# A change to a kernel

A Trainium2 kernel in raw Bass. Each change is traced through the code before it is run; then its result is given, and at the end why.

## The inputs

From the reference program:

~~~python
kernel_name = 'mk_xattn_ffn_d1_seqx_r8_4ef74f'
~~~

The reference program's inputs, by name, type and shape:

~~~text
x: float32 [32, 128, 128]
ctx_1024: float32 [32, 128, 128]
mask_BxS2_bf1: bool [32, 128]
L0_xattn_Wq: float32 [128, 128]
L0_xattn_Wkv: float32 [256, 128]
L0_xattn_Wc: float32 [128, 128]
L0_ffn_router_w: float32 [8, 128]
L0_ffn_w1: float32 [8, 512, 128]
L0_ffn_b1: float32 [8, 512]
L0_ffn_w2: float32 [8, 128, 512]
L0_ffn_b2: float32 [8, 128]
~~~

## The kernel

This version passes the check below. Parts that the changes do not touch are left out, as marked.

~~~python
from contextlib import ExitStack
import concourse.bass as bass
from concourse import mybir
F32 = mybir.dt.float32
BF16 = mybir.dt.bfloat16
U8 = mybir.dt.uint8
I32 = mybir.dt.int32
U32 = mybir.dt.uint32
ALU = mybir.AluOpType
ACT = mybir.ActivationFunctionType
AX = mybir.AxisListType
P = 128
BATCH, SEQ, D = 32, 128, 128
# ... lines 14 to 18 left out
GT = GB * SEQ
# ... lines 20 to 27 left out
Q_PARTS = (0, 0, 1, 1, 0, 2)
K_PARTS = (0, 1, 0, 1, 2, 0)
SLOTS = 8
SIDE = 6
PART_DMAS = len(Q_PARTS)
UNITS = HEADS // 4
LAG = 3
LAST_SLOT = BATCH + LAG + 1
# ... lines 36 to 45 stand in the diff
REGION_BITS = 13
REGION = 1 << REGION_BITS
IDLE = 8 * REGION - P
ROW = D + 2
TILES = TOKENS * TOPK // P + EXPERTS - 1
SPLIT = 6
FIRST_ROWS = SPLIT * GB * SEQ * TOPK
FIRST = (FIRST_ROWS - EXPERTS * (P - 1)) // P
# ... lines 54 to 57 left out
SEND_TILE = {5: (6, 0), 7: (6, 1), 9: (6, 2), 11: (6, 3), 13: (6, 4), 15: (6, 5), 17: (6, 6), 18: (6, 7),
             20: (7, 0), 21: (7, 1), 22: (7, 2), 24: (7, 3), 25: (7, 4), 26: (7, 5), 28: (7, 6), 29: (7, 7)}
FOUND_TILE = 60
ADD_TILE = 63
TRING = 12
WRING = 6
# ... lines 64 to 70 stand in the diff
TABLE_STEPS = FIRST_STEPS + 32
def bf16_parts(value):
    import numpy as np
    rest, parts = np.float32(value), []
    for _ in range(3):
        bits = np.array(rest, np.float32).view(np.uint32)
        top = np.array((int(bits) & 0xFFFF0000), np.uint32).view(np.float32)
        parts.append(float(top))
        rest = np.float32(rest - top)
    return parts
def xattn_ffn(nc, x, ctx_t, mask, mask_t, wq_t, wkv_t, wc_t, router_t, w1_t, b1, w2_t, b2, out):
    stack = ExitStack()
    with stack:
# ... lines 84 to 105 left out
        stats, stats2 = (sb(name, [P, BATCH, 6]) for name in ("stats", "stats2"))
        rstd, var_eps, qscale, mean_diff, moment_sum, diff_sq = (
            sb(name, [P, BATCH]) for name in ("rstd", "var_eps", "qscale", "mean_diff", "moment_sum", "diff_sq"))
        rstd2, var2, offset, minus_mean, mean_diff2, diff_sq2, moment2 = (
            sb(name, [P, BATCH]) for name in
            ("rstd2", "var2", "offset", "minus_mean", "mean_diff2", "diff_sq2", "moment2"))
        sums2 = sb("sums2", [P, BATCH, 2])
# ... lines 113 to 118 left out
        kpart = [sb(f"kpart{i}", [P, GT], BF16) for i in range(3)]
        krest, qrest = sb("krest", [P, GT]), sb("qrest", [P, GT])
# ... lines 121 to 152 left out
        before = sb("before", [P, P], BF16)
        ones_b = sb("ones_b", [P, P], BF16)
        rows_out = [sb(f"rows_out{i}", [P, GB, TOPK, ROW]) for i in range(RR)]
        normed_t = sb("normed_t", [P, GT])
        logits, masked, tmp8 = (
            [sb(f"{name}{i}", [P, GB, EXPERTS]) for i in range(RR)] for name in ("logits", "masked", "tmp8"))
        chosen = [sb(f"chosen{i}", [P, TOPK, GB, EXPERTS]) for i in range(RR)]
        top = [[sb(f"top{k}_{i}", [P, GB]) for i in range(RR)] for k in range(TOPK)]
        index, gap, ratio = ([sb(f"{name}{i}", [P, GB]) for i in range(RR)] for name in ("index", "gap", "ratio"))
        row_f = [sb(f"row_f{i}", [P, TOPK, GB]) for i in range(RR)]
        row_i = [sb(f"row_i{i}", [P, TOPK, GB], U32) for i in range(RR)]
        picked = sb("picked", [P, BATCH, EXPERTS], BF16)
# ... lines 165 to 171 left out
        def carve(region):
            at = [0]
            def take(words):
                at[0] += words
                assert at[0] <= region.shape[1], (at[0], region.shape)
                return region[:, at[0] - words:at[0]]
# ... lines 178 to 180 left out
        assert 2 * BATCH * D == 2 * (RING - 1) * SW and (SPLIT - 1) % RING == RING - 1
# ... lines 182 to 210 left out
        rank_ps = [tail[:, 2 * SEQ:2 * SEQ + GB * EXPERTS] if r < SPLIT else feed[:, 0:GB * EXPERTS] for r in range(ROUND)]
# ... lines 212 to 239 left out
        ranks_set = sem("ranks_set")
# ... lines 241 to 260 left out
        k_split = sem("k_split")
# ... lines 262 to 265 left out
        shift_split = sem("shift_split")
# ... lines 267 to 271 left out
        attn_copied = sem("attn_copied")
# ... lines 273 to 280 left out
        ln2_moments = sem("ln2_moments")
        ln2_var = sem("ln2_var")
# ... lines 283 to 289 left out
        route_steps = [sem(f"route_steps{i}") for i in range(RR)]
# ... lines 291 to 321 left out
        LN_PARTS = ((0, GB), (GB, 2 * GB), (2 * GB, 4 * GB), (4 * GB, BATCH))
# ... lines 323 to 329 left out
        def routed(eng, r, n):
            eng.wait_ge(route_steps[r % RR], ROUTE_STEPS * (r // RR) + n)
        def batches(r):
            return slice(ROUNDS[r], ROUNDS[r + 1])
        def rows_gone(eng, r):
            eng.wait_ge(rows_sent[r % RR], 16 * TOPK * GB * (r // RR + 1))
        def feeding(s, lag):
            g, off = divmod(s + lag, GB)
            return g if off == 0 and 2 <= g < GROUPS else None
        def routing(s, lag):
            r, off = divmod(s - lag, GB)
            return r if off == 0 and 0 <= r < ROUND - 1 else None
# ... lines 342 to 354 left out
        def terms_to_stack(queue, g):
            for tile, terms in ((kstack[g % RING], key_terms_d), (qstack[g % RING], query_terms_d)):
                src = terms[g].rearrange("h s t -> (h s) t").rearrange("s (o t) -> s o t", o=1)
                queue.dma_start(tile[SIDE::SLOTS], src.to_broadcast([2 * SLOTS, PAIRS, GT])).then_inc(terms_loaded, 16)
        def part_to_stack(queue, g, part, side):
            if side == "k":
                tile, parts, src, landed = kstack[g % RING], K_PARTS, kpart[part], k_loaded
            else:
                tile, parts, src, landed = qstack[g % RING], Q_PARTS, qpart[part], q_loaded
            for slot in range(len(parts)):
                if parts[slot] == part:
                    queue.dma_start(tile[slot::SLOTS], src[:]).then_inc(landed, 16)
        block = stack.enter_context(nc.Block())
        @block.sync
        def _(sp):
# ... lines 370 to 382 left out
            def load_part(g, part, side):
                if side == "k":
                    sp.wait_ge(k_split, 4 * g + (1, 3, 4)[part])
                else:
                    sp.wait_ge(q_split, 4 * g + (1, 3, 4)[part])
                part_to_stack(sp, g, part, side)
# ... lines 389 to 396 left out
            load_part(0, 0, "k")
# ... lines 398 to 400 left out
            load_part(0, 1, "k")
            load_part(0, 2, "k")
# ... lines 403 to 408 left out
            for part in range(3):
                load_part(1, part, "k")
            sp.wait_ge(mask_stored, 16)
            load_ctx(2)
            for part in range(3):
                load_part(1, part, "q")
            sp.dma_start(xs[:, 4 * GB:, :], x[:, 4 * GB:, :]).then_inc(x_loaded[3], 16)
            sp.wait_ge(cleared, RING)
            for s in range(BATCH + 1):
                g = feeding(s, 5)
                if g is not None:
                    load_terms(g)
# ... lines 421 to 435 stand in the diff
                    load_shift(s - 1)
                g = feeding(s, 9)
                if g is not None and g >= RING:
                    sp.wait_ge(v_done, 2 * (g - RING + 1))
                    load_ctx(g)
# ... lines 441 to 449 left out
            def load_tile(t, r, reuse):
# ... lines 451 to 454 left out
                at = sp.value_load(start_of[0:1, t:t + 1], min_val=0, max_val=IDLE)
                sp.dma_start(xg[r], dispatch_d[bass.ds(at, P), :]).then_inc(xg_loaded[r], 16)
                sp.dma_start(w1_ring[t % WRING][:], w1_t.rearrange("p e f -> p (e f)")[:, bass.ds(((at >> REGION_BITS) & (EXPERTS - 1)) * FF, FF)]
                             ).then_inc(w1_loaded[t % WRING], 16)
            def store_pad(e):
                at = sp.value_load(last_row_i[0:1, e:e + 1], min_val=0, max_val=EXPERTS * REGION - P)
                sp.dma_start(dispatch_d[bass.ds(at, P), :], pad_row[:]).then_inc(pads_sent, 16)
            sp.wait_ge(table_steps, FIRST_STEPS)
            for r in range(SPLIT - RR, SPLIT):
# ... lines 464 to 466 left out
            for t in range(AHEAD, TILES):
# ... lines 468 to 473 left out
                if t == FIRST:
                    for r in range(SPLIT, ROUND):
# ... lines 476 to 479 left out
            for g in range(SPLIT):
# ... lines 481 to 484 left out
            for g in range(SPLIT, GROUPS):
# ... lines 486 to 488 left out
            for g in range(SPLIT, GROUPS):
# ... lines 490 to 494 left out
        def _(pool):
# ... lines 496 to 508 left out
            def mask_ctx(g):
# ... lines 510 to 513 left out
                nc.gpsimd.tensor_tensor(ctx_m[g % 2][:], ctx_sb[g % RING][:], kmask[g % RING][:], ALU.mult).then_inc(ctx_masked, 1)
            def query_scale(part):
# ... lines 516 to 521 left out
                nc.gpsimd.tensor_tensor(qscale[:, first:end], rstd[:, first:end], mask_cols[:, first:end],
                                        ALU.mult).then_inc(ln_scale, 1)
            def scale_rows(g):
# ... lines 525 to 529 left out
                nc.gpsimd.tensor_tensor(xq[:], xs[:, part, :], scale, ALU.mult).then_inc(xq_ready, 1)
            def split_low(g, rest, parts, split):
                pool.wait_ge(split, 4 * g + 3)
                nc.gpsimd.tensor_tensor(parts[2][:], rest[:], parts[1][:], ALU.subtract).then_inc(split, 1)
# ... lines 534 to 536 left out
            split_low(0, krest, kpart, k_split)
            mask_ctx(1)
            split_low(0, qrest, qpart, q_split)
# ... lines 540 to 542 left out
            split_low(1, krest, kpart, k_split)
# ... lines 544 to 547 left out
            split_low(1, qrest, qpart, q_split)
# ... lines 549 to 551 left out
            def constants():
# ... lines 553 to 557 left out
                nc.gpsimd.memset(ones_b[:], 1.0).then_inc(ranks_set, 1)
                nc.gpsimd.memset(before[:], 1.0).then_inc(before_set, 1)
                pool.wait_ge(before_set, 1)
                nc.gpsimd.affine_select(out=before[:], in_=before[:], compare_op=ALU.is_gt, fill=0.0, base=0,
                                        pattern=[[1, P]], channel_multiplier=-1).then_inc(ranks_set, 1)
                pool.wait_ge(iotas_made, 5)
            def row_scale(r):
                at = batches(r)
                pool.wait_ge(ln2_var, r + 1)
                nc.gpsimd.tensor_tensor(rstd2[:, at], var2[:, at], minus_half[:].to_broadcast([P, GB]), ALU.pow).then_inc(ln2_rstd, 1)
                nc.gpsimd.tensor_scalar(minus_mean[:, at], sums2[:, at, 0], -0.5, None, ALU.mult).then_inc(ln2_rstd, 1)
                pool.wait_ge(ln2_rstd, 2 * r + 2)
                nc.gpsimd.tensor_tensor(offset[:, at], minus_mean[:, at], rstd2[:, at], ALU.mult).then_inc(offset_made, 1)
            def place_rows(r):
                if r >= RR:
                    rows_gone(pool, r - RR)
                for k in range(TOPK):
                    nc.gpsimd.tensor_copy(rows_out[r % RR][:, 0:GB, k, D + 1].bitcast(I32),
                                          place_i[:, k, batches(r)]).then_inc(rows_placed, 1)
            def copy_rows(r):
                pool.wait_ge(rows_normed, ROUNDS[r + 1])
                rows = rows_out[r % RR]
                nc.gpsimd.tensor_copy(rows[:, 0:GB, 1, 0:D], rows[:, 0:GB, 0, 0:D]).then_inc(rows_copied, 1)
            def send_ready(r):
                routed(pool, r, ROUTE_STEPS)
# ... lines 583 to 585 left out
            def send_row(r, n):
                k, b = divmod(n, GB)
                nc.gpsimd.indirect_dma_start(
                    out=dispatch_d, out_offset=bass.IndirectOffsetOnAxis(ap=row_i[r % RR][:, k, b:b + 1], axis=0),
                    in_=rows_out[r % RR][:, b, k, :], in_offset=None).then_inc(rows_sent[r % RR], 16)
# ... lines 591 to 595 left out
            def top_gap(r):
                i = r % RR
                routed(pool, r, TOP_STEP)
                nc.gpsimd.tensor_tensor(gap[i][:], top[1][i][:], top[0][i][:], ALU.subtract).then_inc(gap_made, 1)
            def last_ratio(r):
                pool.wait_ge(gap_made, r + 1)
                nc.gpsimd.tensor_tensor(ratio[r % RR][:], euler[:].to_broadcast([P, GB]), gap[r % RR][:],
                                        ALU.pow).then_inc(ratio_done, 1)
            def sum_round(r):
                first = ROUNDS[r]
                routed(pool, r, PICKED_STEP)
                if r:
                    pool.wait_ge(carried, r)
                nc.gpsimd.tensor_tensor(pair_sum[:], picked[:, first:first + 2, :], picked[:, first + 2:first + 4, :],
                                        ALU.add).then_inc(summed, 1)
                pool.wait_ge(summed, 2 * r + 1)
                nc.gpsimd.tensor_tensor(round_sum[:], pair_sum[:, 0, :], pair_sum[:, 1, :], ALU.add).then_inc(summed, 1)
                pool.wait_ge(summed, 2 * r + 2)
                nc.gpsimd.tensor_tensor(carry[:, r + 1, :], carry[:, r, :], round_sum[:], ALU.add).then_inc(carried, 1)
            sent = [0] * ROUND
            for s in range(LAST_SLOT + 1):
# ... lines 617 to 622 left out
                r = routing(s, 14)
                if r is not None and r < SPLIT:
                    top_gap(r)
                    sum_round(r)
                g = feeding(s, 7)
                if g is not None:
                    mask_ctx(g)
# ... lines 630 to 639 stand in the diff
                if r is not None:
                    place_rows(r)
                r = routing(s, 12)
                if r is not None:
                    copy_rows(r)
                for r, count in SEND_COUNT.get(s, ()):
# ... lines 646 to 651 left out
                r = routing(s, 9)
                if r is not None:
                    row_scale(r)
            assert sent[:SPLIT] == [GB * TOPK] * SPLIT
# ... lines 656 to 659 left out
            def store_tile(t, r, first=False):
# ... lines 661 to 663 left out
                nc.gpsimd.tensor_tensor(wait_taker[:], zero[:], zero[:], ALU.add).then_inc(wait_taken, 1)
# ... lines 665 to 684 left out
        def _(act):
# ... lines 686 to 689 left out
            def split_k(g, bank):
# ... lines 691 to 693 left out
                nc.scalar.activation(kpart[0][:], bank[:], ACT.Copy).then_inc(k_split, 1)
            def split_k_rest(g):
                act.wait_ge(k_split, 4 * g + 2)
                nc.scalar.activation(kpart[1][:], krest[:], ACT.Copy).then_inc(k_split, 1)
# ... lines 698 to 724 left out
            def copy_attn(n):
# ... lines 726 to 728 left out
                nc.scalar.activation(attn_t[:].rearrange("p c q -> p (c q)"), tail[:, 0:2 * SEQ], ACT.Copy).then_inc(attn_copied, 1)
# ... lines 730 to 741 left out
            def norm_rows(r, half):
# ... lines 743 to 745 left out
                for b in range(2 * half, 2 * half + 2):
                    n = ROUNDS[r] + b
                    nc.scalar.activation(rows_out[r % RR][:, b, 0, 0:D], xs[:, n, :], ACT.Identity, bias=offset[:, n:n + 1],
# ... lines 749 to 755 left out
            def share_ratio(r):
                act.wait_ge(gap_made, r + 1)
                nc.scalar.activation(ratio[r % RR][:, 0:GB], gap[r % RR][:, 0:GB], ACT.Exp).then_inc(ratio_done, 1)
# ... lines 759 to 762 left out
            split_k_rest(0)
# ... lines 764 to 774 left out
            copy_xqt(1, heads)
            split_k(1, tail)
            split_k_rest(1)
            split_q(1, heads)
            split_q_rest(1)
            for s in range(LAST_SLOT + 1):
# ... lines 781 to 786 stand in the diff
                g = feeding(s, 5)
                if g is not None:
                    copy_xqt(g, feed)
                g = feeding(s, 4)
                if g is not None:
                    split_q(g, feed)
                if 0 <= e < BATCH:
                    exp(e, 1)
                if 0 <= a < BATCH:
                    copy_attn(a)
                if 0 < s <= BATCH:
                    copy_shift(s - 1, p if p >= 0 else None)
# ... lines 799 to 805 stand in the diff
                    copy_v(g, half)
                r, half = rows_half(s) or (None, 0)
                if r is not None:
                    copy_normed(r, half)
                if 0 <= e < BATCH:
                    exp(e, 2)
                    exp(e, 3)
                r = routing(s, 10)
                if r is not None:
                    norm_rows(r, 0)
# ... lines 816 to 824 stand in the diff
            norm_rows(7, 1)
            def copy_xg(t, i):
                act.wait_ge(xg_turned, t + 1)
                nc.scalar.activation(xg_t[i], xg_ps[i], ACT.Copy).then_inc(xg_copied, 1)
            def gelu(t, i):
                act.wait_ge(bias_added, t + 1)
# ... lines 831 to 835 left out
            for t in range(TILES):
# ... lines 837 to 845 left out
                if FOUND_TILE <= t < FOUND_TILE + SPLIT:
# ... lines 847 to 852 left out
        def _(pe):
# ... lines 854 to 897 left out
            def turn_shift(n, p):
                pe.wait_ge(shift_split, 2 * (n + 1))
# ... lines 900 to 904 left out
            def attend(n):
                pe.wait_ge(exp_done, UNITS * (n + 1))
                pe.wait_ge(v_copied, 2 * (n // GB + 1))
                if n:
                    pe.wait_ge(attn_copied, n)
# ... lines 910 to 917 left out
            def turn_heads(n):
                pe.wait_ge(attn_copied, n + 1)
# ... lines 920 to 933 left out
            def turn_rows(r, half):
                pe.wait_ge(rows_normed, GB * r + 2 * half + 2)
                for b in range(2):
                    last = nc.tensor.transpose(side[:, b * SEQ:(b + 1) * SEQ], rows_out[r % RR][:, 2 * half + b, 0, 0:D], ident[:])
                last.then_inc(rows_turned, 1)
            def turn_last(r):
                pe.wait_ge(rows_normed, GB * (r + 1))
                routed(pe, r - 1, COPY_STEP)
                for b in range(GB):
                    last = nc.tensor.transpose(heads[:, b * SEQ:(b + 1) * SEQ], rows_out[r % RR][:, b, 0, 0:D], ident[:])
# ... lines 944 to 951 left out
            def rank(r):
                routed(pe, r, PICKED_STEP)
                if r:
                    pe.wait_ge(carried, r)
                nc.tensor.matmul(rank_ps[r], before[:], picked[:, batches(r), :].rearrange("p b e -> p (b e)"),
                                 start=True, stop=False)
                for j in range(1, GB):
                    own = picked[:, ROUNDS[r]:ROUNDS[r + 1] - j, :].rearrange("p b e -> p (b e)")
                    nc.tensor.matmul(rank_ps[r][:, j * EXPERTS:GB * EXPERTS], ones_b[:], own, start=False, stop=False)
                nc.tensor.matmul(rank_ps[r], ones_b[:],
                                 carry[:, r, :].rearrange("p (o e) -> p o e", o=1).to_broadcast([P, GB, EXPERTS]),
                                 start=False, stop=True).then_inc(ranks_done, 1)
            def count_rows(r):
                pe.wait_ge(carried, r + 1)
                routed(pe, r, RANK_STEP)
# ... lines 967 to 984 left out
            for s in range(LAST_SLOT + 1):
# ... lines 986 to 988 left out
                    stack_ready(pe, m // GB)
                if e is not None:
                    pe.wait_ge(shift_loaded[e % 2], 16 * (e // 2 + 1))
                scores(m, e, 0)
                scores(m, e, 1)
# ... lines 994 to 1001 stand in the diff
                    if s == 1:
                        pe.wait_ge(q_split, 2)
                    turn_shift(s - 1, p if p >= 0 else None)
                if 0 <= p < BATCH:
                    turn_y(p)
                g, half = value_half(s) or (None, 0)
                if g is not None:
# ... lines 1009 to 1012 left out
                    elif g >= 3:
                        routed(pe, g - 3, COPY_STEP)
                    project_v(g, half)
                r, half = rows_half(s) or (None, 0)
                if r is not None:
                    if half:
                        routed(pe, r, 1)
                    else:
                        pe.wait_ge(v_copied, 2 * min(r + 3, GROUPS))
# ... lines 1022 to 1027 stand in the diff
                    project_router(r, half)
                if 0 <= a < BATCH:
                    if g is not None:
                        pe.wait_ge(v_copied, 2 * g + (s - 1) % GB + 1)
                    turn_heads(a)
                if 0 <= p < BATCH:
# ... lines 1034 to 1045 stand in the diff
                g = feeding(s, 7)
                if g is not None:
                    pe.wait_ge(q_split, 4 * (g - 1) + 2)
                    project_k(g, feed)
                g = feeding(s, 6)
                if g is not None:
                    pe.wait_ge(k_split, 4 * g + 2)
                    turn_xq(g, feed)
                g = feeding(s, 5)
# ... lines 1055 to 1086 left out
            for t in range(TILES):
# ... lines 1088 to 1092 left out
                if t == 0:
                    pe.wait_ge(table_steps, 1)
                    rank(6)
# ... lines 1096 to 1099 left out
                if t == 13:
                    routed(pe, 6, RANK_STEP)
                    rank(7)
# ... lines 1103 to 1109 left out
        def _(dve):
# ... lines 1111 to 1113 left out
            def row_moments(part):
                at = slice(*LN_PARTS[part])
                dve.wait_ge(ln_stats, at.stop)
                nc.vector.tensor_tensor(mean_diff[:, at], stats[:, at, 1], stats[:, at, 4], ALU.subtract).then_inc(ln_moments, 1)
                nc.vector.tensor_tensor(moment_sum[:, at], stats[:, at, 2], stats[:, at, 5], ALU.add).then_inc(ln_moments, 1)
                dve.wait_ge(ln_moments, 4 * part + 2)
                nc.vector.scalar_tensor_tensor(out=diff_sq[:, at], in0=mean_diff[:, at], scalar=0.25, in1=mean_diff[:, at],
                                               op0=ALU.mult, op1=ALU.mult).then_inc(ln_moments, 1)
                nc.vector.tensor_scalar(moment_sum[:, at], moment_sum[:, at], 1.0 / D, EPS,
                                        ALU.mult, ALU.add).then_inc(ln_moments, 1)
                dve.wait_ge(ln_moments, 4 * part + 4)
                nc.vector.tensor_tensor(var_eps[:, at], moment_sum[:, at], diff_sq[:, at], ALU.add).then_inc(ln_var, 1)
            def split_rest(g, bank, rest, parts, split):
                dve.wait_ge(split, 4 * g + 1)
                nc.vector.tensor_tensor(rest[:], bank[:], parts[0][:], ALU.subtract).then_inc(split, 1)
# ... lines 1129 to 1131 left out
                if u == 0:
                    dve.wait_ge(shift_cleared, 2)
                    if n >= 2:
                        dve.wait_ge(shift_turned, n - 1)
                nc.vector.tensor_reduce(shift4[n % 2][:, hp, 0, 4 * m:4 * m + 4], smax[hp][:], AX.X, ALU.max,
                                        negate=True).then_inc(max_taken, 1)
# ... lines 1138 to 1148 stand in the diff
            def normalise(n):
                dve.wait_ge(denom_done, n + 1)
                if n:
                    dve.wait_ge(yt_done, n)
                nc.vector.tensor_tensor(y[:], heads_ps[:, :, 0:HD],
                                        denom[:].rearrange("p (h o) -> p h o", o=1).to_broadcast([P, HEADS, HD]),
                                        ALU.mult).then_inc(y_ready, 1)
            def residual(n):
                dve.wait_ge(proj_done, n + 1)
                nc.vector.tensor_tensor(xs[:, n, :], xs[:, n, :], prep[:, 0:D], ALU.add).then_inc(resid_done, 1)
            def row_stats2(n):
                dve.wait_ge(resid_done, n + 1)
                nc.vector.bn_stats(stats2[:, n, :], xs[:, n, :]).then_inc(ln2_stats, 1)
# ... lines 1162 to 1169 stand in the diff
                nc.vector.scalar_tensor_tensor(out=diff_sq2[:, at], in0=mean_diff2[:, at], scalar=0.25, in1=mean_diff2[:, at],
# ... lines 1171 to 1177 stand in the diff
            def copy_logits(r, half):
                dve.wait_ge(logits_done, 2 * r + half + 1)
                nc.vector.tensor_copy(logits[r % RR][:, 2 * half:2 * half + 2, :], logits_ps[0]).then_inc(route_steps[r % RR], 1)
            def copy_last_logits(r):
                dve.wait_ge(logits_done, 2 * r + 1)
                for half in range(2):
                    nc.vector.tensor_copy(logits[r % RR][:, 2 * half:2 * half + 2, :],
                                          logits_ps[1][:, 2 * half:2 * half + 2, :]).then_inc(route_steps[r % RR], 1)
            def top_first(r):
                i = r % RR
                routed(dve, r, COPY_STEP)
                nc.vector.tensor_reduce(top[0][i][:], logits[i][:], AX.X, ALU.max).then_inc(route_steps[i], 1)
# ... lines 1190 to 1196 stand in the diff
                nc.vector.scalar_tensor_tensor(out=tmp8[i][:], in0=tmp8[i][:], scalar=-float(EXPERTS), in1=ids,
                                               op0=ALU.mult, op1=ALU.add).then_inc(route_steps[i], 1)
            def choose_number(r, k):
                i = r % RR
                routed(dve, r, (5, 11)[k])
                nc.vector.tensor_reduce(index[i][:], tmp8[i][:], AX.X, ALU.min).then_inc(route_steps[i], 1)
            def choose(r, k):
                i = r % RR
                routed(dve, r, (6, 12)[k])
                nc.vector.scalar_tensor_tensor(out=chosen[i][:, k], in0=ids, scalar=-float(EXPERTS), in1=wide(index[i]),
                                               op0=ALU.add, op1=ALU.is_equal).then_inc(route_steps[i], 1)
            def mask_first(r):
                i = r % RR
                routed(dve, r, 7)
                nc.vector.scalar_tensor_tensor(out=masked[i][:], in0=chosen[i][:, 0], scalar=-3.0e38, in1=logits[i][:],
                                               op0=ALU.mult, op1=ALU.add).then_inc(route_steps[i], 1)
            def top_second(r):
                i = r % RR
                routed(dve, r, 8)
                nc.vector.tensor_reduce(top[1][i][:], masked[i][:], AX.X, ALU.max).then_inc(route_steps[i], 1)
# ... lines 1217 to 1224 stand in the diff
                                        first_row[:].rearrange("p (o e) -> p o e", o=1).to_broadcast([P, GB, EXPERTS]),
                                        ALU.add).then_inc(route_steps[r % RR], 1)
            def chosen_ranks(r):
# ... lines 1228 to 1241 stand in the diff
                dve.wait_ge(ratio_done, r + 1)
# ... lines 1243 to 1257 stand in the diff
                ins.then_inc(mask_prep, 1)
            def cast_kmask(g):
                ctx_ready(dve, g)
                nc.vector.tensor_copy(kmask[g][:], kmask8[g][:]).then_inc(kmask_cast, 1)
            nc.vector.memset(key_terms[:, 0:5:2, :], 1.0).then_inc(terms_cleared, 1)
            nc.vector.memset(key_terms[:, 6:8, :], 0.0).then_inc(terms_cleared, 1)
# ... lines 1264 to 1268 left out
            step(nc.vector.tensor_scalar(mask_cols[:], mask_cols8[:], float(HD) ** -0.5, None, ALU.mult))
            cast_kmask(0)
            dve.wait_ge(kmask_cast, 1)
            nc.vector.tensor_tensor(ctx_m[0][:], ctx_sb[0][:], kmask[0][:], ALU.mult).then_inc(ctx_masked, 1)
# ... lines 1273 to 1277 left out
            for s in range(3):
                step(nc.vector.tensor_scalar(key_terms[:, 2 * s + 1, :], mask_rows[:], -neg[s], neg[s], ALU.mult, ALU.add))
                step(nc.vector.tensor_copy(query_terms[:, 2 * s + 1, :], mask_rows[:]))
            assert steps[0] == MASK_STEPS
            split_rest(0, feed, krest, kpart, k_split)
# ... lines 1283 to 1287 left out
            split_rest(1, tail, krest, kpart, k_split)
# ... lines 1289 to 1298 left out
            def tiles_of(rows, limits, to):
# ... lines 1300 to 1302 left out
                link(nc.vector.tensor_reduce(to, over, AX.X, ALU.add))
            def run_sum(n, hops, start=0):
                if start == 0:
                    link(nc.vector.tensor_copy(ends[0][:, 0:n], seg_tiles[:, 0:n]))
                for i, hop in enumerate(hops, start):
                    a, b = ends[i % 2], ends[(i + 1) % 2]
                    link(nc.vector.tensor_copy(b[:, 0:hop], a[:, 0:hop]))
                    link(nc.vector.tensor_tensor(b[:, hop:n], a[:, hop:n], a[:, 0:n - hop], ALU.add))
# ... lines 1311 to 1318 left out
            def weigh_passed(first, count, n, step):
                link(nc.vector.tensor_tensor(cells(passed2, first, count, n), cells(passed, first, count, n),
                                             over_tiles(step, count, n), ALU.mult))
            def add_passed(first, count, n, to):
                link(nc.vector.tensor_reduce(to[:, first:first + count], cells(passed2, first, count, n), AX.X, ALU.add))
# ... lines 1324 to 1327 left out
            def first_table():
                last = run_sum(EXPERTS, (1, 2, 4))
                link(nc.vector.tensor_scalar(seg_step[:, 0:EXPERTS], seg_tiles[:, 0:EXPERTS], -float(P), float(REGION),
                                             ALU.mult, ALU.add))
                at = slice(0, FIRST)
                mark_passed(0, FIRST, EXPERTS, last)
                link(nc.vector.tensor_reduce(expert_f[:, at], cells(passed, 0, FIRST, EXPERTS), AX.X, ALU.add))
                link(nc.vector.tensor_copy(expert_of[:, at], expert_f[:, at]))
                weigh_passed(0, FIRST, EXPERTS, seg_step)
                add_passed(0, FIRST, EXPERTS, tile_f[0])
                link(nc.vector.scalar_tensor_tensor(out=tile_f[1][:, at], in0=tile_no[:, at], scalar=float(P), in1=tile_f[0][:, at],
                                                    op0=ALU.mult, op1=ALU.add))
                link(nc.vector.tensor_copy(start_of[:, at], tile_f[1][:, at]))
# ... lines 1341 to 1344 left out
            def last_counts():
                dve.wait_ge(total_done, 2)
                link(nc.vector.tensor_tensor(last_row[:], total_ps, first_row[:], ALU.add))
# ... lines 1348 to 1352 left out
            def segments():
                link(nc.vector.tensor_tensor(seg_tiles[:, EXPERTS:], reach[:, EXPERTS:], reach[:, 0:2 * EXPERTS], ALU.subtract))
                link(nc.vector.scalar_tensor_tensor(
# ... lines 1356 to 1358 left out
                    op0=ALU.mult, op1=ALU.add))
            def segment_steps():
                link(nc.vector.tensor_tensor(seg_step, seg_row[:, 1:], seg_row[:, 0:SEGS], ALU.subtract))
                link(nc.vector.scalar_tensor_tensor(out=seg_step, in0=seg_tiles, scalar=-float(P), in1=seg_step,
                                                    op0=ALU.mult, op1=ALU.add))
            def later_starts():
                at = slice(FIRST, TILES)
                link(nc.vector.scalar_tensor_tensor(out=tile_f[1][:, at], in0=tile_no[:, at], scalar=float(P), in1=tile_f[0][:, at],
                                                    op0=ALU.mult, op1=ALU.add))
                link(nc.vector.tensor_scalar(tile_f[0][:, at], tile_f[1][:, at], float(IDLE), None, ALU.min))
                link(nc.vector.tensor_copy(start_of[:, at], tile_f[0][:, at]))
# ... lines 1370 to 1373 left out
            for s in range(LAST_SLOT + 1):
# ... lines 1375 to 1383 left out
                    const(nc.vector.memset(carry[:, 0, :], 0.0))
                    const(nc.vector.memset(pad_row[:], 0.0))
                    const(nc.vector.memset(pad_row[:, D + 1:D + 2].bitcast(I32), DROPPED))
                    assert consts[0] == PAD_CONSTS
                tops = routing(s, 13)
                ranked = routing(s, 14)
# ... lines 1390 to 1397 stand in the diff
                    take_max(m, 1)
                r = routing(s, 9)
                if r is not None:
                    moments2_sums(r)
                g = feeding(s, 6)
                if g is not None:
                    split_rest(g, feed, krest, kpart, k_split)
                g = feeding(s, 4)
                if g is not None:
                    split_rest(g, feed, qrest, qpart, q_split)
                if tops is not None:
                    choose_number(tops, 0)
                    choose(tops, 0)
# ... lines 1411 to 1418 stand in the diff
                if r is not None:
                    moments2_var(r)
# ... lines 1421 to 1428 stand in the diff
                if tops is not None:
                    choose(tops, 1)
                if ranked is not None and ranked < SPLIT:
                    share_first(ranked)
                if m < BATCH:
# ... lines 1434 to 1438 left out
                if tops is not None:
                    pick(tops)
                if ranked is not None and ranked < SPLIT:
                    share_second(ranked)
                if 0 <= a < BATCH:
                    normalise(a)
                r, half = rows_half(s) or (None, 0)
                if r is not None:
                    copy_logits(r, half)
                if 0 <= p < BATCH:
                    residual(p)
# ... lines 1450 to 1457 stand in the diff
                    const(nc.vector.tensor_scalar(tile_full, tile_lim, float(P - 1), None, ALU.add))
                    const(nc.vector.tensor_copy(tile_no, tile_no_i[:]))
                    const(nc.vector.tensor_copy(seg_row[:, 0:EXPERTS], first_row[0:1, :]))
                    const(nc.vector.memset(seg_row[:, SEGS:SEGS + 1], float(EXPERTS * REGION)))
                    const(nc.vector.memset(seg_expert, 1.0))
# ... lines 1463 to 1494 left out
            def add_bias(t, i, e):
# ... lines 1496 to 1499 left out
                nc.vector.tensor_tensor(biased[i].rearrange("p (c t) -> p c t", c=FC),
                                        up_ps[i].rearrange("p (c t) -> p c t", c=FC), bias, ALU.add).then_inc(bias_added, 1)
            def sum_y(t, i, e):
                dve.wait_ge(down_done, t + 1)
                if t >= 2:
                    dve.wait_ge(y_gated, t - 1)
# ... lines 1506 to 1521 stand in the diff
                if t == 5:
                    mark_equal(7, 0)
                    mark_number(7, 0)
                if t == 6:
                    choose_number(7, 0)
# ... lines 1527 to 1531 left out
                    mark_equal(7, 1)
                    mark_number(7, 1)
                if t == 9:
                    choose_number(7, 1)
                    choose(7, 1)
                if t == 10:
# ... lines 1538 to 1554 stand in the diff
                    all_tiles()
                if t == 21:
                    segments()
                if t == 22:
                    segment_steps()
                if t == 23:
# ... lines 1561 to 1577 left out
                if ADD_TILE <= t < ADD_TILE + SPLIT:
                    add_found(t - ADD_TILE)
            def add_found(g):
                part = slice(GB * g, GB * (g + 1))
                dve.wait_ge(found_loaded[g], 32)
                for k in range(TOPK):
                    nc.vector.tensor_tensor(xs[:, part, :], xs[:, part, :], found[k][:, part, :], ALU.add).then_inc(found_added, 1)
# ... lines 1585 to 1595 left out
            for g in range(SPLIT, GROUPS):
# ... lines 1597 to 1631 left out
~~~

## The check

Each version is built for the chip and then run in the instruction-level simulator with its race detector on. The run must end, and the outputs must be finite and agree with the reference within bounds. A version can fail by a data race, a semaphore race, a deadlock, NaN or inf, wrong values, a read of memory that it has not written, or a refusal by the build. The simulator fills memory that was never written with NaN and refuses most reads of bytes that still belong to an earlier tile.

## Change 1, to the kernel above

~~~diff
--- before.py
+++ after.py
@@ -36,10 +36,11 @@
 ROUNDS = (0, 4, 8, 12, 16, 20, 24, 28, 32)
 ROUND = len(ROUNDS) - 1
 RR = 3
-SEND_COUNT = {34: ((5, 2),), 35: ((5, 3),), 36: ((5, 3),)}
+SEND_COUNT = {35: ((5, 3),), 36: ((5, 3),)}
 for _r in range(5):
-    for _s, _count in ((14, 1), (15, 3), (16, 2), (17, 2)):
-        SEND_COUNT[4 * _r + _s] = ((_r, _count),)
+    for _s in range(15, 19):
+        SEND_COUNT[4 * _r + _s] = ((_r, 2),)
+SEND_COUNT[34] = ((4, 2), (5, 2))
 RING = 3
 TOKENS = BATCH * SEQ
 TOPK = 2
@@ -64,7 +65,7 @@
 AHEAD = 2
 DROPPED = 2 * TOKENS + 1
 VW = 16
-COPY_STEP, TOP_STEP, PICKED_STEP, RANK_STEP, ROUTE_STEPS = 2, 9, 14, 15, 21
+COPY_STEP, TOP_STEP, PICKED_STEP, RANK_STEP, ROUTE_STEPS = 2, 9, 14, 18, 21
 PAD_CONSTS = 5
 FIRST_STEPS = 18
 PADS_STEP = FIRST_STEPS + 5
@@ -421,15 +422,13 @@
                     load_part(g, 0, "k")
                 g = feeding(s, 4)
                 if g is not None:
+                    load_part(g, 1, "k")
                     load_part(g, 0, "q")
                 g = feeding(s, 3)
                 if g is not None:
-                    load_part(g, 1, "k")
+                    load_part(g, 2, "k")
                     load_part(g, 1, "q")
                 g = feeding(s, 2)
-                if g is not None:
-                    load_part(g, 2, "k")
-                g = feeding(s, 1)
                 if g is not None:
                     load_part(g, 2, "q")
                 if s:
@@ -630,10 +629,10 @@
                 g = feeding(s, 6)
                 if g is not None:
                     scale_rows(g)
+                g = feeding(s, 4)
+                if g is not None:
+                    split_low(g, krest, kpart, k_split)
                 g = feeding(s, 3)
-                if g is not None:
-                    split_low(g, krest, kpart, k_split)
-                g = feeding(s, 2)
                 if g is not None:
                     split_low(g, qrest, qpart, q_split)
                 r = routing(s, 10)
@@ -781,6 +780,8 @@
                 e, a, p = s - LAG, s - LAG - 1, s - LAG - 2
                 if 0 <= e < BATCH:
                     exp(e, 0)
+                if s == 34:
+                    share_ratio(SPLIT - 1)
                 g = feeding(s, 6)
                 if g is not None:
                     split_k(g, feed)
@@ -799,7 +800,7 @@
                 if 0 <= p < BATCH:
                     copy_yt(p)
                 r = routing(s, 14)
-                if r is not None and r < SPLIT:
+                if r is not None and r < SPLIT - 1:
                     share_ratio(r)
                 g, half = value_half(s) or (None, 0)
                 if g is not None:
@@ -816,9 +817,11 @@
                 r = routing(s, 11)
                 if r is not None:
                     norm_rows(r, 1)
+                g = feeding(s, 5)
+                if g is not None:
+                    split_k_rest(g)
                 g = feeding(s, 4)
                 if g is not None:
-                    split_k_rest(g)
                     split_q_rest(g)
             share_ratio(6)
             norm_rows(7, 0)
@@ -994,8 +997,8 @@
                 if 0 <= a < BATCH:
                     if a == 0:
                         pe.wait_ge(k_split, 6)
-                    r = routing(s, 14)
-                    if r is not None:
+                    r = routing(s, 15)
+                    if r is not None and r < SPLIT:
                         routed(pe, r, RANK_STEP)
                     attend(a)
                 if 0 < s <= BATCH:
@@ -1022,6 +1025,12 @@
                     turn_rows(r, half)
                 scores(m, e, 2)
                 scores(m, e, 3)
+                ranked = SPLIT - 1 if s == 33 else routing(s, 14)
+                if ranked is not None and (ranked < SPLIT - 1 or s == 33):
+                    if ranked == 0:
+                        pe.wait_ge(ranks_set, 2)
+                    pe.wait_ge(attn_copied, a + 1)
+                    rank(ranked)
                 if r is not None:
                     if r == 0 and half == 0:
                         pe.wait_ge(router_loaded, 16)
@@ -1034,12 +1043,6 @@
                     if p == 0:
                         pe.wait_ge(out_weights_loaded, 16)
                     project_y(p)
-                r = routing(s, 13)
-                if r is not None and r < SPLIT:
-                    if r == 0:
-                        pe.wait_ge(ranks_set, 2)
-                    pe.wait_ge(attn_copied, a + 1)
-                    rank(r)
                 if s == 34:
                     pe.wait_ge(q_split, 4 * (GROUPS - 1) + 2)
                     count_rows(SPLIT - 1)
@@ -1138,11 +1141,13 @@
             def split_high(n):
                 whole, high = shift4[n % 2], high4[n % 2]
                 dve.wait_ge(max_taken, UNITS * (n + 1))
-                nc.vector.tensor_tensor(whole[:, :, 1, :], whole[:, :, 0, :], high[:, :, 0, :], ALU.subtract).then_inc(shift_split, 1)
+                nc.vector.scalar_tensor_tensor(out=whole[:, :, 1, :], in0=whole[:, :, 0, :], scalar=1.0, in1=high[:, :, 0, :],
+                                               op0=ALU.mult, op1=ALU.subtract).then_inc(shift_split, 1)
             def split_rest_of(n):
                 whole, high = shift4[n % 2], high4[n % 2]
                 dve.wait_ge(shift_split, 2 * n + 1)
-                nc.vector.tensor_tensor(whole[:, :, 2, :], whole[:, :, 1, :], high[:, :, 1, :], ALU.subtract).then_inc(shift_split, 1)
+                nc.vector.scalar_tensor_tensor(out=whole[:, :, 2, :], in0=whole[:, :, 1, :], scalar=1.0, in1=high[:, :, 1, :],
+                                               op0=ALU.mult, op1=ALU.subtract).then_inc(shift_split, 1)
             def take_denoms(n):
                 dve.wait_ge(heads_done, n + 1)
                 nc.vector.reciprocal(denom[:], heads_ps[:, :, HD]).then_inc(denom_done, 1)
@@ -1162,8 +1167,10 @@
             def moments2_sums(r):
                 at = batches(r)
                 dve.wait_ge(ln2_stats, at.stop)
-                nc.vector.tensor_tensor(sums2[:, at, :], stats2[:, at, 1:3], stats2[:, at, 4:6], ALU.add).then_inc(ln2_moments, 1)
-                nc.vector.tensor_tensor(mean_diff2[:, at], stats2[:, at, 1], stats2[:, at, 4], ALU.subtract).then_inc(ln2_moments, 1)
+                nc.vector.scalar_tensor_tensor(out=sums2[:, at, :], in0=stats2[:, at, 1:3], scalar=1.0, in1=stats2[:, at, 4:6],
+                                               op0=ALU.mult, op1=ALU.add).then_inc(ln2_moments, 1)
+                nc.vector.scalar_tensor_tensor(out=mean_diff2[:, at], in0=stats2[:, at, 1], scalar=1.0, in1=stats2[:, at, 4],
+                                               op0=ALU.mult, op1=ALU.subtract).then_inc(ln2_moments, 1)
             def moments2_var(r):
                 at = batches(r)
                 dve.wait_ge(ln2_moments, 4 * r + 2)
@@ -1171,7 +1178,8 @@
                                                op0=ALU.mult, op1=ALU.mult).then_inc(ln2_moments, 1)
                 nc.vector.tensor_scalar(moment2[:, at], sums2[:, at, 1], 1.0 / D, EPS, ALU.mult, ALU.add).then_inc(ln2_moments, 1)
                 dve.wait_ge(ln2_moments, 4 * r + 4)
-                nc.vector.tensor_tensor(var2[:, at], moment2[:, at], diff_sq2[:, at], ALU.add).then_inc(ln2_var, 1)
+                nc.vector.scalar_tensor_tensor(out=var2[:, at], in0=moment2[:, at], scalar=1.0, in1=diff_sq2[:, at],
+                                               op0=ALU.mult, op1=ALU.add).then_inc(ln2_var, 1)
             ids = iota8[:].rearrange("p (o e) -> p o e", o=1).to_broadcast([P, GB, EXPERTS])
             def wide(t):
                 return t[:].rearrange("p (b o) -> p b o", o=1).to_broadcast([P, GB, EXPERTS])
@@ -1190,7 +1198,8 @@
             def mark_equal(r, k):
                 i, src = r % RR, (logits, masked)[k]
                 routed(dve, r, (3, 9)[k])
-                nc.vector.tensor_tensor(tmp8[i][:], src[i][:], wide(top[k][i]), ALU.is_equal).then_inc(route_steps[i], 1)
+                nc.vector.scalar_tensor_tensor(out=tmp8[i][:], in0=src[i][:], scalar=0.0, in1=wide(top[k][i]),
+                                               op0=ALU.add, op1=ALU.is_equal).then_inc(route_steps[i], 1)
             def mark_number(r, k):
                 i = r % RR
                 routed(dve, r, (4, 10)[k])
@@ -1217,8 +1226,8 @@
             def pick(r):
                 i = r % RR
                 routed(dve, r, PICKED_STEP - 1)
-                nc.vector.tensor_tensor(picked[:, batches(r), :], chosen[i][:, 0], chosen[i][:, 1],
-                                        ALU.add).then_inc(route_steps[i], 1)
+                nc.vector.scalar_tensor_tensor(out=picked[:, batches(r), :], in0=chosen[i][:, 0], scalar=1.0, in1=chosen[i][:, 1],
+                                               op0=ALU.mult, op1=ALU.add).then_inc(route_steps[i], 1)
             def row_ranks(r):
                 dve.wait_ge(ranks_done, r + 1)
                 nc.vector.tensor_tensor(tmp8[r % RR][:], rank_ps[r].rearrange("p (b e) -> p b e", b=GB),
@@ -1228,14 +1237,15 @@
                 i = r % RR
                 routed(dve, r, RANK_STEP)
                 ranks = tmp8[i][:].rearrange("p (o b) e -> p o b e", o=1).to_broadcast([P, TOPK, GB, EXPERTS])
-                nc.vector.tensor_tensor(chosen[i][:], chosen[i][:], ranks, ALU.mult).then_inc(route_steps[i], 1)
+                nc.vector.scalar_tensor_tensor(out=chosen[i][:], in0=chosen[i][:], scalar=1.0, in1=ranks,
+                                               op0=ALU.mult, op1=ALU.mult).then_inc(route_steps[i], 1)
             def row_numbers(r):
                 i = r % RR
-                routed(dve, r, 16)
+                routed(dve, r, 19)
                 nc.vector.tensor_reduce(row_f[i][:], chosen[i][:], AX.X, ALU.add).then_inc(route_steps[i], 1)
             def row_indices(r):
                 i = r % RR
-                routed(dve, r, 17)
+                routed(dve, r, 20)
                 nc.vector.tensor_copy(row_i[i][:], row_f[i][:]).then_inc(route_steps[i], 1)
             def share_sum(r):
                 i = r % RR
@@ -1243,15 +1253,15 @@
                 nc.vector.tensor_scalar(index[i][:], ratio[i][:], 1.0, None, ALU.add).then_inc(route_steps[i], 1)
             def share_first(r):
                 i = r % RR
-                routed(dve, r, 19)
+                routed(dve, r, 15)
                 if r >= RR:
                     rows_gone(dve, r - RR)
                 nc.vector.reciprocal(rows_out[i][:, :, 0, D], index[i][:]).then_inc(route_steps[i], 1)
             def share_second(r):
                 i = r % RR
-                routed(dve, r, 20)
-                nc.vector.tensor_tensor(rows_out[i][:, :, 1, D], rows_out[i][:, :, 0, D], ratio[i][:],
-                                        ALU.mult).then_inc(route_steps[i], 1)
+                routed(dve, r, 16)
+                nc.vector.scalar_tensor_tensor(out=rows_out[i][:, :, 1, D], in0=rows_out[i][:, :, 0, D], scalar=1.0, in1=ratio[i][:],
+                                               op0=ALU.mult, op1=ALU.mult).then_inc(route_steps[i], 1)
             steps = [0]
             def step(ins):
                 steps[0] += 1
@@ -1390,8 +1400,9 @@
                 if tops is not None:
                     mark_equal(tops, 0)
                     mark_number(tops, 0)
-                if ranked is not None and ranked < SPLIT:
-                    chosen_ranks(ranked)
+                numbered = routing(s, 15)
+                if numbered is not None and numbered < SPLIT - 1:
+                    chosen_ranks(numbered)
                 if 0 <= p - 1 < BATCH:
                     row_stats2(p - 1)
                 if m < BATCH:
@@ -1411,8 +1422,8 @@
                     mask_first(tops)
                     top_second(tops)
                     mark_equal(tops, 1)
-                if ranked is not None and ranked < SPLIT:
-                    row_numbers(ranked)
+                if numbered is not None and numbered < SPLIT - 1:
+                    row_numbers(numbered)
                 if m < BATCH:
                     take_max(m, 2)
                 r = routing(s, 9)
@@ -1421,8 +1432,9 @@
                 if tops is not None:
                     mark_number(tops, 1)
                     choose_number(tops, 1)
+                if numbered is not None and numbered < SPLIT - 1:
+                    row_indices(numbered)
                 if ranked is not None and ranked < SPLIT:
-                    row_indices(ranked)
                     share_sum(ranked)
                 if m < BATCH:
                     take_max(m, 3)
@@ -1450,8 +1462,12 @@
                 r = routing(s, 12)
                 if r is not None:
                     top_first(r)
-                if tops is not None:
-                    row_ranks(tops)
+                if ranked is not None and ranked < SPLIT:
+                    row_ranks(ranked)
+                if ranked == SPLIT - 1:
+                    chosen_ranks(ranked)
+                    row_numbers(ranked)
+                    row_indices(ranked)
                 if s == 30:
                     dve.wait_ge(sexp_done, UNITS * GB * SPLIT)
                     const(nc.vector.tensor_copy(tile_lim, tile_lim_i[:]))
@@ -1506,16 +1522,16 @@
                 nc.vector.tensor_tensor(y_sum[i], down_ps[i], b2_sb[:, bass.ds(e * D, D)], ALU.add).then_inc(y_summed, 1)
             def between(t):
                 if t == 0:
+                    share_sum(6)
+                    share_first(6)
+                if t == 1:
+                    share_second(6)
                     row_ranks(6)
-                if t == 1:
+                if t == 2:
                     chosen_ranks(6)
                     row_numbers(6)
-                if t == 2:
+                if t == 3:
                     row_indices(6)
-                    share_sum(6)
-                if t == 3:
-                    share_first(6)
-                    share_second(6)
                 if t == 4:
                     copy_last_logits(7)
                     top_first(7)
@@ -1538,17 +1554,18 @@
                     pick(7)
                 if t == 11:
                     old_tiles()
+                if t == 12:
+                    share_sum(7)
+                    share_first(7)
+                if t == 13:
+                    share_second(7)
                 if t == 14:
                     row_ranks(7)
+                if t == 15:
                     chosen_ranks(7)
-                if t == 15:
                     row_numbers(7)
+                if t == 16:
                     row_indices(7)
-                if t == 16:
-                    share_sum(7)
-                    share_first(7)
-                if t == 17:
-                    share_second(7)
                 if t == 19:
                     last_counts()
                 if t == 20:
~~~

### Trace

1. The hunks, in order.
   - SEND_COUNT: sends move one slot later, two per slot, and slot 34 carries (4,2),(5,2). RANK_STEP goes from 15 to 18.
   - Sync: load_part k1 moves to feeding 4, k2 to 3, q2 stays at 2. Pool: split_low k at 4, q at 3.
   - ACT: share_ratio(5) moves early in slot 34; split_k_rest moves to feeding 5.
   - PE: the attend guard uses routing(s, 15). rank moves between scores(m, e, 3) and project_router, at routing(s, 14), with round 5 at s == 33; the old block after project_y goes.
   - DVE: many tensor_tensor become scalar_tensor_tensor. Step waits are renumbered to 19, 20, 15, 16. chosen_ranks, row_numbers and row_indices move to routing 15, row_ranks to 14, and round 5 does all of them at the end of slot 34.
   - between(t): the shares of rounds 6 and 7 come before the ranks.

2. SEND_COUNT. The loop fills 4r+15 to 4r+18 for r = 0..4, so slots 15 to 34. Slot 34 is then rewritten with (4,2),(5,2). Round 4 gets 2+2+2+2 = 8 and round 5 gets 2+3+3 = 8, as `assert sent[:SPLIT] == [GB * TOPK] * SPLIT` asks. This closes.

3. Route steps. pick gives 14. share_sum gives 15, share_first waits 15 and gives 16, share_second waits 16 and gives 17. row_ranks gives 18 = RANK_STEP, chosen_ranks waits 18 and gives 19, row_numbers waits 19, row_indices waits 20 and gives 21 = ROUTE_STEPS. All are on DVE. In slot 14 share_sum(0), share_first, share_second, row_ranks run in that order; in slot 15 the other three. Rounds 6 and 7 in between() keep the order too (t = 0, 1, 2, 3 and t = 12 to 16). The counts close.

4. The rewritten arithmetic. `(a*1.0) - b`, `(a*1.0) + b` and `(src + 0.0) is_equal top` keep the values, with the same operands and outputs. No second PSUM tensor enters, which matters because the Trainium skill's PSUM page allows a VectorE instruction one PSUM tensor input. This closes.

5. Split parts. For g = 2, feeding(s, 5) is s = 3, so split_k_rest waits k_split 4g+2 from split_rest at feeding 6, s = 2. Pool's split_low waits 4g+3 at s = 4, after ACT's s = 3. Sync's load_part(g, 1, "k") waits 4g+3 at s = 4 and part 2 waits 4g+4 at s = 5. For q, split_q_rest is at s = 4, pool at s = 5 and the load at s = 6. Each wait is met by an earlier slot.

6. Is tail, which holds rank_ps for r < 6, protected from the next attend? rank(0) runs in slot 14 after `attn_copied, a + 1`; DVE's row_ranks(0) ends slot 14; attend in slot 15 waits RANK_STEP through routing(15, 15) = 0. Round 5 is different: rank in slot 33, row_ranks at the end of DVE slot 34, and attend(30) in slot 34 has no guard since 34-15 = 19. DVE's row_ranks(5) stands behind normalise(30), which needs denom_done 31, hence heads_done 31 and so turn_heads(30), which waits `attn_copied, n + 1`. attend(30) and its copy are therefore finished before the read, and attend(31) in slot 35 waits RANK_STEP of round 5. The write in slot 34 covers columns 0:256 and leaves the rank columns alone. No race appears here.

7. Can the new place of rank be reached by what it waits for? rank(r) begins with `routed(pe, r, PICKED_STEP)`. For r = 0..4 it runs in slot 4r+14, while pick(r) was in DVE slot 4r+13 (tops = routing(s, 13)). Those are a slot apart, so fine. For r = 5, s = 33: routing(33, 13) = 20/4 = 5, so pick(5) is in DVE slot 33, the same slot.

8. What must DVE pass in slot 33 before pick(5)? The printed order is ... choose(tops, 1), share_first, a left-out stretch 1434 to 1438, pick, share_second, `if 0 <= a < BATCH: normalise(a)`. normalise waits `denom_done, n + 1`, and denom_done is raised by take_denoms on DVE itself, which waits `heads_done, n + 1`. Nothing printed between pick and normalise calls take_denoms; the loop from line 1390 to 1457 is otherwise printed, so its call lies in 1375-1383 or 1434-1438. Either is ahead of pick.

9. Which batch is a on DVE? PE's turn_y(p), which uses y, comes before scores(m, e, 2) and (m, e, 3), whereas DVE's normalise comes after take_max(m, 3). A normalise(p) in the same slot would thus already block the passing version, so normalise(p) is a slot earlier: a = s - 4, as ACT prints. In slot 33 a = 29.

10. So DVE in slot 33 does take_denoms(29), waiting heads_done 30. heads_ps holds the turned attention, produced by `turn_heads(n)`, which waits `attn_copied, n + 1`; its increment line is left out, but the denominators it feeds are columns HD of heads_ps. copy_attn(29) is in ACT slot 33, so turn_heads(29) cannot be in an earlier slot; PE calls `turn_heads(a)` in slot 33, after the place of project_router.

11. The circle: PE slot 33 runs scores 2 and 3, then rank(5), waiting step 14 of round 5 (21*1+14 = 35 on route_steps2). That step comes from pick(5) on DVE. DVE stands at take_denoms(29), waiting heads_done 30, which only turn_heads(29) gives, further down PE's own stream. In the removed code rank stood after turn_heads(a) and project_y(p), so the same-slot pick was reachable. Could PE pass rank meanwhile? Its stream has the wait in program order, so turn_heads is never issued. A separate path to step 35 does not exist, since only DVE increments route_steps.

12. The remaining places, briefly: ACT's share_ratio(5) in slot 34 needs top_gap(5), whose TOP_STEP comes before take_denoms(29) in DVE slot 33, so it adds no circle. count_rows(5) in slot 34 is never reached.

13. Weighing: arithmetic, counts and the tail bank close. The wait of rank(5) in slot 33 on a pick that sits behind turn_heads(29) holds on every schedule. The left-out lines only hide the exact place of take_denoms and the heads_done increment; the printed order leaves no place that breaks the circle. The forecast is a deadlock in slot 33.

Verdict before the run: it deadlocks (chance of passing: 7 in 100).

### Result

The version deadlocked.

~~~text
DeadlockException: Deadlock detected!
simulate(): machine quiescent with 7 timeline(s) still parked — deadlock:
  Core 0: PE waits for DVE, DVE waits for PE.
  Core 0: PE is stuck at I-7242 (EventSemaphore, just before kernel.py:959): route_steps2 (Sem178) is 34 and must be >= 35. DVE I-12020 (TensorScalarPtr, kernel.py:1229) would add 1, but comes 1 instruction after I-12018, where DVE is stuck; 7 more instructions would add to it.
  Core 0: DVE is stuck at I-12018 (Reciprocal, kernel.py:1153): heads_done (Sem159) is 29 and must be >= 30. PE I-7251 (Matmult, kernel.py:926) would add 1, but comes 8 instructions after I-7242, where PE is stuck; 2 more instructions would add to it.
  Core 0: ACT is stuck at I-4139 (EventSemaphore, just before kernel.py:735): sexp_done (Sem155) is 124 and must be >= 125. PE I-7260 (Matmult, kernel.py:885) would add 1, but comes 15 instructions after I-7242, where PE is stuck; 3 more instructions would add to it.
  Core 0: PL is stuck at I-2660 (EventSemaphore, just before kernel.py:608): route_steps2 (Sem178) is 34 and must be >= 35. DVE I-12020 (TensorScalarPtr, kernel.py:1229) would add 1, but comes 1 instruction after I-12018, where DVE is stuck; 7 more instructions would add to it.
  Core 0: SP is stuck at I-329 (EventSemaphore, just before kernel.py:454): table_steps (Sem193) is 0 and must be >= 18. DVE I-12062 (TensorCopy, kernel.py:1336) would add 1, but comes 24 instructions after I-12018, where DVE is stuck; 49 more instructions would add to it.
~~~

## Trying a fix

Step 11 of the trace found this circle: PE stands at rank(5), route_steps2 34 of 35, and DVE at take_denoms(29), heads_done 29 of 30. Only rank(5) must return behind turn_heads(29) and project_y; rounds 0 to 4 rank a slot after their pick and can stay.

~~~diff
--- before.py
+++ after.py
@@ -1026,6 +1026,6 @@
                 scores(m, e, 2)
                 scores(m, e, 3)
-                ranked = SPLIT - 1 if s == 33 else routing(s, 14)
-                if ranked is not None and (ranked < SPLIT - 1 or s == 33):
+                ranked = routing(s, 14)
+                if ranked is not None and ranked < SPLIT - 1:
                     if ranked == 0:
                         pe.wait_ge(ranks_set, 2)
@@ -1044,4 +1044,7 @@
                         pe.wait_ge(out_weights_loaded, 16)
                     project_y(p)
+                if s == 33:
+                    pe.wait_ge(attn_copied, a + 1)
+                    rank(SPLIT - 1)
                 if s == 34:
                     pe.wait_ge(q_split, 4 * (GROUPS - 1) + 2)
~~~

turn_heads(29) now precedes the wait for step 35, so DVE passes take_denoms(29) and reaches pick(5). The copy of attend(29) is still awaited, and row_ranks(5) stays ordered after attend(30) and before attend(31). count_rows(5) follows project_y in slot 34, so its wait is reachable. What may remain hidden lies after slot 33: the earlier shares of rounds 6 and 7 depend on left-out ratio and gap lines. That risk is moderate. Chance of passing: 84 in 100.

The patched version passed the check.

The run confirms that the circle is gone and that no second fault hid behind it; the patched version was not run on a chip. The patch cures the fault and gives up only the early place of round 5's rank. Its `attn_copied` wait repeats that of `turn_heads(29)` and adds no order. "Only rank(5) must return behind turn_heads(29) and project_y" asks too much: the circle needs only the place behind `turn_heads(29)`. For round 6, "left-out ratio" is false: `share_ratio(6)` is printed.

## Why change 1 failed

The rule, from code and message: a wait holds up later instructions of its engine. Before the change, `rank(5)` already shared slot 33 with its pick, and its place after `turn_heads(a)` let DVE go on. Not run on a chip, but the waits are unsatisfiable there too, which the Trainium skill's hang page names as a cause of hangs.

The trace in hindsight. Steps 7 to 11 decided it.

Two details are false. Step 1: "q2 stays at 2". The diff moves `load_part(g, 2, "q")` from `feeding(s, 1)` to `feeding(s, 2)`. The forecast does not rest on it, and step 5 uses the correct new slot. Step 5's "Each wait is met by an earlier slot" is too broad: DVE's `split_rest(g, feed, qrest, qpart, q_split)` stands at `feeding(s, 4)`, so `split_q_rest` at s = 4 is fed from its own slot. The change leaves both calls in that slot, and the patched version completes with them there.

Step 8 left the place of take_denoms open between two unprinted stretches, and step 10 inferred the heads_done increment from unprinted lines. The message settles both: the pick is I-12020, just behind the Reciprocal I-12018, so the later stretch holds the call, and the increment is the Matmult I-7251, which stands behind PE's wait. Step 6's tail argument rests partly on unprinted attend lines; the patched version completes with that ordering.

To carry over. When a call that waits on another engine is moved earlier on its own engine, check for each round, special cases such as the last one included, whether the awaited increment stands behind a wait that, directly or through other engines, needs an instruction that now comes after the moved call on its own engine.
